# A change to a kernel

A Trainium2 kernel in raw Bass. Each change is traced through the code before it is run; then its result is given, and at the end why.

## The inputs

From the reference program:

~~~python
kernel_name = 'mk_gps_d4_gnn_r8_0fbc34'
~~~

The reference program's inputs, by name, type and shape:

~~~text
x: float32 [1250, 512]
src: int32 [20000]
dst: int32 [20000]
L0_gnn_W: float32 [512, 512]
L0_gnn_b: float32 [512]
L0_mix_ln1_g: float32 [2, 512]
L0_mix_ln1_b: float32 [2, 512]
L0_mix_ln2_g: float32 [2, 512]
L0_mix_ln2_b: float32 [2, 512]
L0_mix_Wq: float32 [2, 512, 512]
L0_mix_bq: float32 [2, 512]
L0_mix_Wk: float32 [2, 512, 512]
L0_mix_bk: float32 [2, 512]
L0_mix_Wv: float32 [2, 512, 512]
L0_mix_bv: float32 [2, 512]
L0_mix_Wo: float32 [2, 512, 512]
L0_mix_bo: float32 [2, 512]
L0_mix_proj: float32 [2, 256, 64]
L0_mix_W1: float32 [2, 512, 2048]
L0_mix_b1: float32 [2, 2048]
L0_mix_W2: float32 [2, 2048, 512]
L0_mix_b2: float32 [2, 512]
L0_ffn_gate_w: float32 [8, 512]
L0_ffn_w1: float32 [8, 512, 128]
L0_ffn_b1: float32 [8, 128]
L0_ffn_w2: float32 [8, 128, 512]
L0_ffn_b2: float32 [8, 512]
L0_ffn_sw1: float32 [512, 512]
L0_ffn_sb1: float32 [512]
L0_ffn_sw2: float32 [512, 512]
L0_ffn_sb2: float32 [512]
L1_gnn_W_l: float32 [512, 512]
L1_gnn_b_l: float32 [512]
L1_gnn_W_r: float32 [512, 512]
L1_gnn_gamma: float32 [512]
L1_gnn_beta: float32 [512]
L1_mix_norm_w: float32 [1, 1, 512]
L1_mix_w_qkv: float32 [512, 1536]
L1_mix_mem_kv: float32 [2, 8, 64, 8]
L1_mix_w_out: float32 [512, 512]
L1_mix_b_out: float32 [512]
L1_mix_out_norm_w: float32 [1, 1, 512]
L1_ffn_gw1: float32 [512, 256]
L1_ffn_gb1: float32 [256]
L1_ffn_gw2: float32 [256, 8]
L1_ffn_gb2: float32 [8]
L1_ffn_we1: float32 [8, 512, 1024]
L1_ffn_be1: float32 [8, 1024]
L1_ffn_we2: float32 [8, 1024, 512]
L1_ffn_be2: float32 [8, 512]
L2_gnn_W1: float32 [512, 512]
L2_gnn_b1: float32 [512]
L2_gnn_W2: float32 [512, 512]
L2_gnn_b2: float32 [512]
L2_mix_Wqkv: float32 [1536, 512]
L2_mix_Wout: float32 [512, 512]
L2_mix_bout: float32 [512]
L2_ffn_gate_w: float32 [512, 8]
L2_ffn_w1: float32 [8, 512, 256]
L2_ffn_w2: float32 [8, 256, 256]
L2_ffn_w3: float32 [8, 256, 512]
L2_ffn_n1: float32 [8, 256]
L2_ffn_n2: float32 [8, 256]
L3_gnn_W: float32 [512, 512]
L3_gnn_b: float32 [512]
L3_mix_W_v: float32 [512, 512]
L3_mix_W_theta: float32 [512, 512]
L3_ffn_gate_w: float32 [8, 512]
L3_ffn_w1: float32 [8, 512, 256]
L3_ffn_b1: float32 [8, 256]
L3_ffn_w2: float32 [8, 256, 512]
L3_ffn_b2: float32 [8, 512]
~~~

## The kernel

This version passes the check below. Parts that the changes do not touch are left out, as marked.

~~~python
from contextlib import ExitStack
import concourse.bass as bass
from concourse import mybir
from concourse.alu_op_type import AluOpType as ALU
ACT = mybir.ActivationFunctionType
F32 = mybir.dt.float32
F16 = mybir.dt.float16
I32 = mybir.dt.int32
AX_X = mybir.AxisListType.X
N = 1250
D = 512
T = 10
R = N // T
# ... lines 14 to 19 left out
HEADS, DH, NBF = 8, 64, 256
NE = 8
DA = DH + 1
UNIT_SLOTS = 2
RAW_SLOTS = 2
ROW_SLOTS = 2
STAGES = 3
WEIGHT_SCALE = 256.0
WS = 1.0 / WEIGHT_SCALE
# ... lines 29 to 56 left out
ROWS = ["L0gb", "bv0", "bo0", "b20", "bv1", "bo1", "b21", "E0", "L0sb2", "L1bout", "L1onw", "gb2", "E1",
# ... lines 58 to 62 left out
TILES = (2 * N + NE * (B - 1)) // B
PICK = 1280
RING_SLOTS = {1: 7, 2: 5, 3: 7}
L2_COLS, L3_COLS = 2560, 2048
ROUTED_AFTER = {1: 39, 2: 45, 3: 46}
STAGED = 4
TILE_ROWS = 6
FIRST_LOADS = {1: 4, 2: 2, 3: 2}
Q1, Q2, Q3 = NE * 4 * KC, NE * L2_COLS // D, NE * L3_COLS // D
SPLIT_AFTER = {4: 8, 5: 8, 16: 8, 17: 8}
SPLIT_AFTER.update({u: 1 for u in [6, 7, 8, 9, 10, 11] + [18, 19, 20, 21, 22, 23, 24, 25, 26, 27, 28, 29]})
assert KC * sum(SPLIT_AFTER.values()) == Q1 + Q2 + Q3
PARTITION_CUTS = [(0, 112), (112, R)]
SEL = 9
PART_ROWS = 72
# ... lines 78 to 84 stand in the diff
    with ctx:
        def sb(name, shape, dt=F32):
            return ctx.enter_context(nc.sbuf_tensor(name, shape, dt))
        sems = {}
        def sem(name):
            if name not in sems:
                sems[name] = ctx.enter_context(nc.semaphore(name))
            return sems[name]
        X = sb("X", [128, T * D])
        ARENA_WIDTHS = [T * D, T * D, KC * N, T * HEADS * DA, KC * N + 2]
        ARENA = sb("ARENA", [128, sum(ARENA_WIDTHS)])
        M, YT, Q, Y, K = (ARENA[:, sum(ARENA_WIDTHS[:i]):sum(ARENA_WIDTHS[:i + 1])] for i in range(5))
        AT = sb("AT", [128, T * N])
# ... lines 98 to 102 left out
        proj = sb("proj", [128, 2, 2 * NBF])
        ident = sb("ident", [128, 128])
        ones = sb("ones", [128, 128])
        tmp = sb("tmp", [128, STAGES, D])
# ... lines 107 to 125 left out
        PS = [ctx.enter_context(nc.psum_tensor(f"ps{i}", [128, 512], F32)) for i in range(8)]
        RING = {"act": [0, 1, 2], "dve": [3, 4, 5], "both": [6, 7]}
        COLUMN_RINGS = ["act", "dve", "act", "dve"]
        A_BANKS = [[0, 1, 2], [3, 4, 5]]
        def nat(buf, t, a=0, b=D):
            return buf[0:R, t * D + a:t * D + b]
        def tr(buf, k, t0, nt, p=128):
# ... lines 133 to 142 left out
        def stack(h, t0, nt, p0=0, p1=128):
# ... lines 144 to 267 left out
        w_tab = proj[:, 0, 320:320 + TILES]
# ... lines 269 to 284 left out
        slot_sb, slot_z = K[:, 4800:4827], K[:, 4854:4881]
# ... lines 286 to 290 left out
        ring3 = [ARENA[:, i * L3_COLS:(i + 1) * L3_COLS].bitcast(F16) for i in range(RING_SLOTS[3])]
# ... lines 292 to 295 left out
        tile_y = [Y[:, 4096 + i * D:4096 + (i + 1) * D] for i in range(2)]
        h1_rows, h2_rows, s_rows = ([Y[:, 2048 + 512 * j + 256 * i:2304 + 512 * j + 256 * i] for i in range(2)] for j in range(3))
        a_T = [Y[:, 3584 + 256 * i:3840 + 256 * i].bitcast(F16).rearrange("p (h k n) -> p h k n", h=2, k=2) for i in range(2)]
        s_T = [ARENA[:, 12800 + 256 * i:13056 + 256 * i].bitcast(F16).rearrange("p (h k n) -> p h k n", h=2, k=2) for i in range(2)]
        a_rows = [ARENA[:, 13312 + 256 * i:13568 + 256 * i] for i in range(3)]
# ... lines 301 to 313 stand in the diff
        column_banks = []
        row_pos = []
        row_release = []
        class Tally:
            def __init__(self):
                self.seen, self.sent, self.last = {}, {}, None
            def more(self, name, n=1):
                self.seen[name] = self.seen.get(name, 0) + n
                return self.seen[name]
            def one(self, name):
                self.sent[name] = self.sent.get(name, 0) + 1
                self.last = (name, self.sent[name])
                return 1
            def latest(self):
                return sem(self.last[0]), self.last[1]
# ... lines 329 to 339 stand in the diff
            for t0, nt in CH:
                eng.wait_ge(sem("result"), t0 + nt)
                eng.dma_start(out[t0 * R:(t0 + nt) * R, :].rearrange("(t p) d -> p t d", p=R)[p0:p1],
                              X[p0:p1, t0 * D:(t0 + nt) * D].rearrange("p (t d) -> p t d", t=nt)).then_inc(sem("out_stored"), 16)
        block = ctx.enter_context(nc.Block())
        @block.tensor
        def _(pe):
            s = Tally()
            given = {r: [] for r in RING}
            promised = {}
            def left(ring):
                log = given[ring]
                if len(log) < len(RING[ring]):
                    return sem("ident"), 1
                before, value = log[len(log) - len(RING[ring])]
                return sem(before), value
            def bank(ring, name):
                log = given[ring]
                promised[name] = promised.get(name, 0) + 1
                log.append((name, promised[name]))
                return PS[RING[ring][(len(log) - 1) % len(RING[ring])]]
            def loaded():
                return sem("quarter_split"), KC * (len(unit_release) + 1)
            def unit():
                u = len(unit_release)
                unit_release.append(None)
                slot = units[:, u % UNIT_SLOTS, :]
# ... lines 367 to 446 left out
                    ins.then_inc(sem("filled_dve"), 1)
# ... lines 448 to 469 left out
                    pe.matmul(banks[dt][0:R, :], at_sel[first][:, dt * R:(dt + 1) * R], x_sel[first], start=False, stop=True).then_inc(sem("filled_dve"), 1)
# ... lines 471 to 493 left out
            pe.wait_ge(sem("ident"), s.more("ident", 1))
# ... lines 495 to 507 left out
            ins.then_inc(sem("filled_dve"), 1)
# ... lines 509 to 514 left out
            ins.then_inc(sem("filled_dve"), 1)
# ... lines 516 to 573 left out
                ins.then_inc(sem("filled_dve"), 1)
# ... lines 575 to 593 left out
                    ins.then_inc(sem("filled_dve"), 1)
# ... lines 595 to 612 left out
                ins.then_inc(sem("filled_dve"), 1)
            for dep in range(2):
# ... lines 615 to 621 left out
                else:
                    gemm_T([(w, "YT", 0)], "heads", by_chunk=True, lows=[first + 4, first + 8, first + 16],
                           after=lambda i_bank: normed_columns(2) if i_bank == 3 else None)
# ... lines 625 to 644 left out
                        pe.transpose(o[0:2, 0:R], kh[:, 2 * hp:2 * hp + 2], ident[0:R, 0:R]).then_inc(sem("filled_dve"), 1)
# ... lines 646 to 649 left out
                        pe.matmul(o[0:R, 0:2], ones[0:2, 0:R], dg2, start=True, stop=True).then_inc(sem("filled_dve"), 1)
# ... lines 651 to 656 left out
                        ins.then_inc(sem("filled_dve"), 1)
# ... lines 658 to 699 left out
                        ins.then_inc(sem("filled_dve"), 1)
# ... lines 701 to 715 left out
                gemm_N("K", lambda k, g: w[:, g, k, :], "residual", between=beside_tiles)
                free(u, "dve")
                normed_columns(1)
                for b in range(4):
# ... lines 720 to 722 left out
                    if b == 0:
                        gemm_T([(w, "YT", 0)], "hT", by_chunk=True, lows=[first + 4, first + 8, first + 16],
                               after=lambda i_bank: normed_columns(2) if i_bank == 3 else None)
# ... lines 726 to 750 left out
                gate_tiles(o, layer, 0, T).then_inc(sem("filled_dve"), 1)
# ... lines 752 to 767 left out
                gate_chunk(len(CH) - 1).then_inc(sem("filled_dve"), 1)
# ... lines 769 to 775 left out
                ins.then_inc(sem("filled_dve"), 1)
# ... lines 777 to 789 left out
                    pe.matmul(o[0:R, :], combT[:, t * R:(t + 1) * R], offset16[:, :], start=True, stop=True).then_inc(sem("filled_dve"), 1)
            def route():
                pe.wait_ge(sem("routing_consts"), 1)
                pe.wait_ge(sem("routing_step"), s.more("routing_step", 1))
# ... lines 794 to 800 left out
                ins.then_inc(sem("filled_dve"), 1)
            def slot_map():
                pe.wait_ge(sem("routing_step"), s.more("routing_step", 1))
# ... lines 804 to 807 left out
                ins.then_inc(sem("filled_dve"), 1)
            def slot_weights():
                pe.wait_ge(sem("routing_step"), s.more("routing_step", 1))
# ... lines 811 to 814 left out
                ins.then_inc(sem("filled_dve"), 1)
                weights_mapped.append(len(given["dve"]))
            def ring_unit(layer, tile, part=0):
                i = len(ring_uses)
                slot = sum(use[0] == layer for use in ring_uses) % RING_SLOTS[layer]
                ring_uses.append([layer, slot, tile, part, None])
                pe.wait_ge(sem(f"ring_loaded{slot}"), 16 * (ring_before(i) + 1))
# ... lines 822 to 824 left out
            def transposed_rows(g, ring):
                slot = g % TILE_ROWS
                pe.wait_ge(sem(f"rows_gathered{slot}"), s.more(f"rows_gathered{slot}", 16))
# ... lines 828 to 834 left out
            def routed_hidden(layer):
# ... lines 836 to 842 left out
                pe.wait_ge(sem("routing_step"), s.more("routing_step", 1))
                transposed_rows(0, "both")
                for g in range(TILES + 1):
# ... lines 846 to 863 left out
                    if g >= 1:
                        pe.wait_ge(sem("lo_T"), s.more("lo_T", halves))
                        pe.wait_ge(*left("dve"))
                        o = bank("dve", "tile_y")
                        expert_row(o, g - 1, False)
                        for b in range(halves):
# ... lines 870 to 872 left out
                            for i, (kk, gw, h) in enumerate(steps):
                                ins = pe.matmul(o[:, :], tile_H[(g - 1) % 2][:, h, b * KC + kk, :], w2[:, gw, kk, :],
# ... lines 875 to 880 stand in the diff
                    return max(2 * g, 1) if i == 0 else min(2 * g + 3, 2 * TILES)
                def rows_T(rows, signal):
# ... lines 883 to 885 left out
                    for kk in range(2):
                        ins = pe.transpose(o[:, kk * 128:(kk + 1) * 128], rows[:, kk * 128:(kk + 1) * 128], ident[:, :])
                    ins.then_inc(sem("filled_act"), 1)
                pe.wait_ge(sem("routing_step"), s.more("routing_step", 1))
                marks["act_banks"] = len(given["act"])
                transposed_rows(0, "act")
                for g in range(TILES + 2):
# ... lines 893 to 911 left out
                    if 1 <= g <= TILES:
# ... lines 913 to 917 left out
                        for i, (kk, gw, h) in enumerate(steps):
                            ins = pe.matmul(o[:, 0:256], a_T[(g - 1) % 2][:, h, kk, :], w2[:, gw, kk, :], start=(i == 0), stop=(i == len(steps) - 1))
                        ins.then_inc(sem("filled_act"), 1)
                    if g >= 2:
# ... lines 922 to 925 left out
                        o = bank("dve", "tile_y")
                        for i, (kk, gw, h) in enumerate(steps):
# ... lines 928 to 933 stand in the diff
                    u, w = unit()
# ... lines 935 to 1044 left out
                    ins.then_inc(sem("filled_dve"), 1)
# ... lines 1046 to 1069 left out
            route()
            slot_map()
# ... lines 1072 to 1077 stand in the diff
                    pe.wait_ge(sem("x_sel"), s.more("x_sel", 1))
# ... lines 1079 to 1085 stand in the diff
                for c in range(len(CH)):
                    pe.wait_ge(*left(ring))
                    columns[k].append(bank(ring, "agg"))
                for q in range(T):
# ... lines 1090 to 1093 left out
                    if k % 2 == 1 and q >= 4:
                        transposed_group(M, "normed", (k // 2 * 6 + q - 4) // KC, (k // 2 * 6 + q - 4) % KC)
# ... lines 1096 to 1101 stand in the diff
                    columns_rest(k)
            pe.wait_ge(sem("agg"), s.more("agg", 12))
# ... lines 1104 to 1115 left out
            route()
            slot_map()
# ... lines 1118 to 1125 stand in the diff
                if t in HS_GROUPS:
                    for k in range(KC):
# ... lines 1128 to 1133 left out
                for i, (k, g, h) in enumerate(steps):
                    ins = pe.matmul(o[0:R, :], th("K", h, k, t, 1), w[:, g, k, :], start=(i == 0), stop=(i == len(steps) - 1))
                ins.then_inc(sem("filled_dve"), 1)
# ... lines 1137 to 1167 left out
            ins.then_inc(sem("filled_dve"), 1)
# ... lines 1169 to 1196 left out
            slot_map()
# ... lines 1198 to 1203 stand in the diff
            s = Tally()
            def evac(ring, name, dst, width, func=ACT.Identity, bias=0.0, scale=1.0, p=128):
                act.wait_ge(sem(f"filled_{ring}"), s.more(f"filled_{ring}"))
                o = s.bank(ring)
                act.activation(dst, o[0:p, 0:width], func, bias=bias, scale=scale).then_inc(sem(name), s.one(name))
# ... lines 1209 to 1211 left out
            def evac_T(dst, name, func=ACT.Identity, bias=None, scale=WS):
                for k, (t0, nt) in STEPS["k"]:
                    evac("act", name, tr(dst, k, t0, nt), nt * R, func, bias(k) if bias else 0.0, scale)
            def staged(name, hi, width, func=ACT.Identity, bias=0.0, scale=1.0):
# ... lines 1216 to 1221 left out
                act.activation(hi, o[:, 0:width], func, bias=bias, scale=scale).then_inc(sem(name), s.one(name))
                lo_total[0] += 1
                lo_signal.append(lo_total[0])
            def evac_direct(dst, order="c", groups=None):
                for k, (t0, nt) in STEPS[order][slice(*groups)] if groups else STEPS[order]:
# ... lines 1227 to 1229 left out
                    act.activation(th(dst, 0, k, t0, nt), o[:, 0:nt * R], ACT.Identity).then_inc(sem("hi_D"), s.one("hi_D"))
            def evac_columns(k):
                for t0, nt in CH:
# ... lines 1233 to 1235 left out
                    act.activation(th("K", 0, k, t0, nt), o[:, 0:nt * R], ACT.Identity).then_inc(sem("hi_D"), s.one("hi_D"))
# ... lines 1237 to 1250 left out
            def square_rows(slots, tiles, beside=()):
                for t in tiles:
                    if t >= 3:
                        act.wait_ge(sem("squares_read"), s.seen["squares_read"] - 2)
                    act.wait_ge(sem("filled_dve"), s.more("filled_dve"))
                    act.activation(slots[t % 3], s.bank("dve")[0:R, :], ACT.Square, scale=NORM_SCALE).then_inc(sem("squares_of"), s.one("squares_of"))
# ... lines 1257 to 1330 left out
                    act.activation(dstv, o[0:R, 0:nt * R].rearrange("p (s d) -> p s d", s=nt), ACT.Copy).then_inc(sem("AT"), s.one("AT"))
# ... lines 1332 to 1442 left out
            def tile_hi(g, ring):
# ... lines 1444 to 1449 stand in the diff
                for g in range(TILES):
                    if g + 1 < TILES:
                        tile_hi(g + 1, "both")
                    act.wait_ge(sem(f"be1_loaded{g % 4}"), s.more(f"be1_loaded{g % 4}", 16))
                    if g >= 2:
                        act.wait_ge(sem("tile_y"), (layer - 1) * TILES + g - 1)
# ... lines 1456 to 1468 left out
            def routed_normed():
                def gelu_squares(rows, sums):
                    act.wait_ge(sem("filled_act"), s.more("filled_act"))
                    o = s.bank("act")
                    act.activation(rows, o[:, 0:256], ACT.Gelu, scale=WS).then_inc(sem("h_rows"), s.one("h_rows"))
                    act.wait_ge(*s.latest())
                    act.activation(sq_rows, rows, ACT.Square, accum_out=sums).then_inc(sem("ss"), s.one("ss"))
                def part_hi(parts):
                    act.wait_ge(sem("filled_act"), s.more("filled_act"))
                    o = s.bank("act")
                    act.activation(parts[:, 0, :, :].rearrange("p k n -> p (k n)"), o[:, 0:256], ACT.Identity).then_inc(sem("part_hi"), s.one("part_hi"))
                s.more("filled_both", TILES)
                tile_hi(0, "act")
                for g in range(TILES + 2):
# ... lines 1483 to 1490 left out
                    if g + 1 < TILES:
                        tile_hi(g + 1, "act")
                    if 1 <= g <= TILES:
# ... lines 1494 to 1499 stand in the diff
            norm_rows(0, X)
            for c in range(2):
                evac_direct("YT", groups=(4 * c, 4 * c + 3))
                norm_rows(c + 1, X)
# ... lines 1504 to 1514 left out
            for t in range(T):
                act.activation(tmp[0:R, 2, :], nat(M, t), ACT.Square, accum_out=small[0:R, 32 + t:33 + t]).then_inc(sem("act_step"), s.one("act_step"))
# ... lines 1517 to 1525 left out
            def batch_norm(k):
                if k == 0:
                    act.wait_ge(sem("bn_affine"), s.more("bn_affine", 1))
                act.activation(M[:, k * N:(k + 1) * N], M[:, k * N:(k + 1) * N], ACT.Relu,
                               bias=colsT[:, 4 + k:5 + k], scale=colsT[:, k:k + 1]).then_inc(sem("bn_relu"), s.one("bn_relu"))
            def linear_attention(layer):
                mem = layer == 1
                for t in range(T):
                    act.wait_ge(sem("qsub"), s.more("qsub", 1))
                    act.activation(tmp[0:R, t % 2, :], tmp[0:R, t % 2, :], ACT.Exp, scale=row_scale[:, t:t + 1] if mem else WS).then_inc(sem("qexp"), s.one("qexp"))
# ... lines 1536 to 1574 left out
            norm_rows(2, X)
            marks[1] = ("normed", s.sent["normed"])
            evac_direct("YT", groups=(7, 12))
            for k in range(2):
                for t0, nt in CH:
                    evac("act", "gateT", tr(Q, k, t0, nt), nt * R, ACT.Relu, col("L1gb1", k), WS)
            act.wait_ge(sem("gate_in"), s.more("gate_in", 1))
            act.activation(small_k(0), small_k(0), ACT.Exp).then_inc(sem("gate_exp"), s.one("gate_exp"))
# ... lines 1583 to 1589 stand in the diff
            for k in range(KC):
                evac_columns(k)
# ... lines 1592 to 1596 left out
            evac_direct("YT")
            act.wait_ge(sem("gate_in"), s.more("gate_in", 1))
# ... lines 1599 to 1604 stand in the diff
            evac_direct("K", groups=(4, 7))
            norm_rows(2, X, M)
            evac_direct("K", groups=(7, 12))
            for t in range(T):
                act.wait_ge(sem("hs"), s.more("hs", 1))
                act.activation(xs(0, t), nat(Y, t), ACT.Identity).then_inc(sem("xs_hi"), s.one("xs_hi"))
            evac("both", "x_sel", x_sel[0], D, p=SEL)
            for t in range(T):
                act.activation(rows16(0, t), nat(M, t), ACT.Identity).then_inc(sem("row_hi"), s.one("row_hi"))
            for part in range(2):
                for k in range(KC):
                    act.activation(sum_junk, th("K", part, k, 0, T), ACT.Identity, accum_out=column_sums[:, part * KC + k:part * KC + k + 1])                        .then_inc(sem("column_sums"), s.one("column_sums"))
# ... lines 1617 to 1620 left out
            for blocks in LOWER:
                act.wait_ge(sem("filled_act"), s.more("filled_act"))
                o = s.bank("act")
                for k, c in blocks:
                    ins = act.activation(square_part("Q", 0, k, 0, k * 128), o[:, c:c + k * 128], ACT.Identity)
                ins.then_inc(sem("lower_hi"), s.one("lower_hi"))
            for k in reversed(range(KC)):
                staged("G", square_part("YT", 0, k), D, scale=WS)
            for k in range(KC):
                staged("G", square_part("Y", 0, k), D, scale=1.0 / (GRAM_SCALE * N * float(D) ** 0.5))
            ln_root()
            evac_direct("YT")
# ... lines 1633 to 1639 stand in the diff
            s = Tally()
            tt, ts, stt = dve.tensor_tensor, dve.tensor_scalar, dve.scalar_tensor_tensor
# ... lines 1642 to 1650 left out
            def ln_tile(src, dst, name, t):
                dve.bn_stats(stats[0:R, t, :], nat(src, t)).then_inc(sem("dve_step"), s.one("dve_step"))
                for t0, nt in CH:
# ... lines 1654 to 1660 left out
                    dve.reciprocal(rstd[0:R, t0:t0 + nt], std[0:R, t0:t0 + nt]).then_inc(sem("dve_step"), s.one("dve_step"))
                    dve.wait_ge(*s.latest())
                    for i in range(t0, t0 + nt):
                        ts(nat(dst, i), nat(src, i), mv[0:R, i, 0:1], rstd[0:R, i:i + 1], ALU.subtract, ALU.mult).then_inc(sem(name), s.one(name))
# ... lines 1665 to 1668 left out
            def ln_scales(src, t, lows=(), normed=None):
                dve.bn_stats(stats[0:R, t, :], nat(src, t)).then_inc(sem("dve_step"), s.one("dve_step"))
                for t0, nt in CH:
# ... lines 1672 to 1680 left out
                    dve.reciprocal(rstd[0:R, t0:t0 + nt], std[0:R, t0:t0 + nt]).then_inc(sem("dve_step"), s.one("dve_step"))
                    dve.wait_ge(*s.latest())
                    stt(mv[0:R, t0:t0 + nt, 1], mv[0:R, t0:t0 + nt, 0], -1.0, rstd[0:R, t0:t0 + nt], ALU.mult, ALU.mult).then_inc(sem("ln_scales"), s.one("ln_scales"))
            staged = [0]
            def low_part(name, lo, hi, width):
                dve.wait_ge(sem(name), s.more(name))
                tt(lo, tmp[:, staged[0] % STAGES, 0:width], hi, ALU.subtract).then_inc(sem("lo_T"), s.one("lo_T"))
# ... lines 1688 to 1693 left out
                    dve.tensor_copy(th("YT", 0, k, t0, nt), wide).then_inc(sem("dve_step"), s.one("dve_step"))
                    dve.wait_ge(*s.latest())
                    tt(th("YT", 1, k, t0, nt), wide, th("YT", 0, k, t0, nt), ALU.subtract).then_inc(sem("lo_T"), s.one("lo_T"))
# ... lines 1697 to 1712 left out
                    dve.wait_ge(sem("filled_dve"), s.more("filled_dve"))
# ... lines 1714 to 1717 left out
                        tt(nat(dst, t), nat(dst, t), b, ALU.add).then_inc(sem("dve_step"), s.one("dve_step"))
# ... lines 1719 to 1736 left out
            dve.wait_ge(sem("iota"), s.more("iota", 1))
# ... lines 1738 to 1741 left out
                ins.then_inc(sem("dve_step"), s.one("dve_step"))
                dve.wait_ge(*s.latest())
            dve.wait_ge(sem("span_tables"), s.more("span_tables", 1))
            dve.wait_ge(sem("filled_dve"), s.more("filled_dve"))
            o = s.bank("dve")
            then(ts(reach, o[0:T, 0:EROWS], tile_from, None, ALU.is_ge))
            stt(reach, o[0:T, EROWS:2 * EROWS], tile_to, reach, ALU.is_lt, ALU.mult).then_inc(sem("read_dve"), s.one("read_dve"))
# ... lines 1749 to 1757 left out
            ts(span_len128, span_len, -ROUND, 128.0, ALU.add, ALU.mult).then_inc(sem("dve_step"), s.one("dve_step"))
# ... lines 1759 to 1768 left out
            dve.wait_ge(sem("filled_dve"), s.more("filled_dve"))
# ... lines 1770 to 1783 left out
            dve.wait_ge(sem("ident"), 1)
# ... lines 1785 to 1792 left out
            dve.wait_ge(sem("AT"), s.more("AT", 3 * T))
            b = row("L0gb")
            def evict_h(t):
                dve.wait_ge(sem("filled_dve"), s.more("filled_dve"))
# ... lines 1797 to 1822 left out
                    dve.wait_ge(sem("filled_dve"), s.more("filled_dve"))
                    o = s.bank("dve")
                    tt(sel_equal, o[0:R, 0:T].unsqueeze(2).to_broadcast([R, T, SEL]), sel_no.unsqueeze(1).to_broadcast([R, T, SEL]), ALU.is_equal).then_inc(sem("read_dve"), s.one("read_dve"))
# ... lines 1826 to 1841 left out
                dve.wait_ge(sem("filled_dve"), s.more("filled_dve"))
# ... lines 1843 to 1846 left out
                tt(nat(X, t), nat(X, t), v, ALU.add).then_inc(sem("dve_step"), s.one("dve_step"))
# ... lines 1848 to 1867 left out
                dve.wait_ge(sem("filled_dve"), s.more("filled_dve"))
# ... lines 1869 to 1888 left out
                    dve.wait_ge(sem("filled_dve"), s.more("filled_dve"))
# ... lines 1890 to 1908 left out
                        dve.tensor_reduce(kmx[0:R, h:h + 2], o[0:R, :].rearrange("p (h m) -> p h m", h=2), AX_X, ALU.max).then_inc(sem("dve_step"), s.one("dve_step"))
# ... lines 1910 to 1914 left out
                        dve.wait_ge(sem("filled_dve"), s.more("filled_dve"))
                        o = s.bank("dve")
                        dve.tensor_reduce(km2, o[0:2, 0:R], AX_X, ALU.max).then_inc(sem("read_dve"), s.one("read_dve"))
# ... lines 1918 to 1920 left out
                        dve.wait_ge(sem("filled_dve"), s.more("filled_dve"))
# ... lines 1922 to 1930 left out
                        dve.wait_ge(sem("filled_dve"), s.more("filled_dve"))
                        o = s.bank("dve")
                        ts(v_eps[:, heads, :].rearrange("p h c -> p (h c)"), o[0:DA, 0:4], 1e-4, None, ALU.mult).then_inc(sem("read_dve"), s.one("read_dve"))
# ... lines 1934 to 1955 left out
                        dve.tensor_reduce(kmx[0:R, h:h + 2], o[0:R, :].rearrange("p (h m) -> p h m", h=2), AX_X, ALU.max).then_inc(sem("dve_step"), s.one("dve_step"))
# ... lines 1957 to 1960 left out
                        dve.wait_ge(sem("filled_dve"), s.more("filled_dve"))
# ... lines 1962 to 2008 left out
            def ranks():
                def step(ins, name="dve_step"):
                    ins.then_inc(sem(name), s.one(name))
                    dve.wait_ge(*s.latest())
# ... lines 2013 to 2020 left out
                tt(slot_pos.rearrange("p (t e) -> p t e", e=NE), o[0:R, 0:T * NE].rearrange("p (t e) -> p t e", e=NE),
                   first_row[0:R].unsqueeze(1).to_broadcast([R, T, NE]), ALU.add).then_inc(sem("read_dve"), s.one("read_dve"))
# ... lines 2023 to 2041 left out
                def step(ins, name="dve_step"):
                    ins.then_inc(sem(name), s.one(name))
                    dve.wait_ge(*s.latest())
# ... lines 2045 to 2057 left out
            def expert_rows_in_parts(name):
                def step(ins, name="dve_step"):
                    ins.then_inc(sem(name), s.one(name))
                    dve.wait_ge(*s.latest())
                j = ROWS.index(name)
                dve.wait_ge(sem(f"row_loaded{j % ROW_SLOTS}"), 16 * (j // ROW_SLOTS + 1))
                slot = row_slots[:, j % ROW_SLOTS, :]
                step(ts(slot[0:40], slot[0:40], WEIGHT_SCALE, None, ALU.mult))
                step(dve.tensor_copy(expert_rows16[0:40, :], slot[0:40]))
                step(tt(expert_rows16[32:40, :], slot[32:40], expert_rows16[32:40, :], ALU.subtract))
            def expert_rows(name):
                def step(ins, name="dve_step"):
                    ins.then_inc(sem(name), s.one(name))
                    dve.wait_ge(*s.latest())
                row_free(name)
                step(ts(tile_row16, expert_of[0:40, :], row_expert[0:40, :], None, ALU.is_equal), "routing_step")
                dve.wait_ge(sem("filled_dve"), s.more("filled_dve"))
                o = s.bank("dve")
# ... lines 2076 to 2081 stand in the diff
                   ALU.subtract).then_inc(sem("tile_lo"), s.one("tile_lo"))
            def tile_out(layer, g):
                dve.wait_ge(sem("filled_dve"), s.more("filled_dve"))
# ... lines 2085 to 2091 stand in the diff
                tile_lo(0, s.bank("both"))
                for g in range(TILES + 1):
# ... lines 2094 to 2096 left out
                    if g < TILES:
                        for b in range(halves):
                            low_part("tile_h", tile_H[g % 2][:, 1, b * KC:b * KC + ocs, :].rearrange("p k n -> p (k n)"),
# ... lines 2100 to 2105 stand in the diff
                    return s.bank("act")
                def part_lo(parts, o):
                    dve.wait_ge(sem("part_hi"), s.more("part_hi"))
                    tt(parts[:, 1, :, :].rearrange("p k n -> p (k n)"), o[:, 0:256], parts[:, 0, :, :].rearrange("p k n -> p (k n)"),
                       ALU.subtract).then_inc(sem("part_lo"), s.one("part_lo"))
                scales = {}
                s.seen["filled_act"] = marks["act_banks"]
                tile_lo(0, next_act())
                for g in range(TILES + 2):
# ... lines 2115 to 2122 left out
                    if g < TILES:
                        dve.wait_ge(sem("filled_both"), s.more("filled_both"))
# ... lines 2125 to 2132 stand in the diff
                        stt(s_rows[(g - 1) % 2], h2_rows[(g - 1) % 2], rms2[(g - 1) % 2], scales[g - 1][:, 256:512], ALU.mult, ALU.mult)\
# ... lines 2134 to 2153 stand in the diff
                    x_low(normed, i)
# ... lines 2155 to 2157 left out
                def step(ins, name="dve_step"):
                    ins.then_inc(sem(name), s.one(name))
                    dve.wait_ge(*s.latest())
# ... lines 2161 to 2509 left out
        def _(pool):
            pool.memset(ident[:, :], 0.0).then_inc(sem("pool_step"), 1)
            pool.wait_ge(sem("pool_step"), 1)
            pool.affine_select(out=ident[:, :], in_=ident[:, :], compare_op=ALU.not_equal, fill=1.0, base=0,
                               pattern=[[-1, 128]], channel_multiplier=1).then_inc(sem("ident"), 1)
# ... lines 2515 to 2537 left out
            def split_quarter(hi, lo, name, gain=1.0):
# ... lines 2539 to 2545 left out
                pool.tensor_tensor(lo, r, hi, ALU.subtract).then_inc(sem(name), 1)
                step[0] += 2
                quarter[0] += 1
            def routing_constants():
# ... lines 2550 to 2565 left out
                for p in (0, 32):
                    pool.iota(row_expert[p:p + NE, :], pattern=[[1, 1]], base=0, channel_multiplier=1, allow_small_or_imprecise_dtypes=True).then_inc(sem("pool_step"), 1)
                    step[0] += 1
                    pool.wait_ge(sem("pool_step"), step[0])
                pool.affine_select(out=tri8, in_=tri8, compare_op=ALU.is_gt, fill=0.0, base=0, pattern=[[1, NE], [-1, NE]],
                                   channel_multiplier=0).then_inc(sem("routing_consts"), 1)
# ... lines 2572 to 2576 left out
            def routed_experts(layer):
# ... lines 2578 to 2584 left out
                def scatter(g):
                    pool.wait_ge(sem("tile_y"), (layer - 1) * TILES + g + 1)
                    pool.indirect_dma_start(picks_d, bass.IndirectOffsetOnAxis(ap=pick_i[:, g:g + 1], axis=0), tile_y[g % 2], None)\
                        .then_inc(sem(f"picks_stored{g % 2}"), 16)
                def rms(sums, out, signal, name):
                    pool.wait_ge(sem(signal), ps.more(signal))
                    pool_step(pool.tensor_scalar(mean_sq, sums, 1.0 / (256 * WS * WS), 1e-6 / (WS * WS), ALU.mult, ALU.add))
                    pool.tensor_tensor(out, mean_sq, neg_half, ALU.pow).then_inc(sem(name), 1)
                    pool.wait_ge(sem(name), ps.one(name) and ps.sent[name])
                pool.wait_ge(sem("slots"), layer)
# ... lines 2595 to 2600 stand in the diff
                        rms(ss1[g % 2], rms1[g % 2], "ss", "rms")
# ... lines 2602 to 2608 stand in the diff
            for u in range(N_UNITS):
# ... lines 2610 to 2635 left out
        def _(sp):
            sp.dma_start(edges_i[0], src_in.rearrange("(r c) -> r c", r=EROWS)).then_inc(sem("edges_loaded"), 16)
            sp.dma_start(edges_i[1], dst_in.rearrange("(r c) -> r c", r=EROWS)).then_inc(sem("edges_loaded"), 16)
            for p0, p1 in PARTITION_CUTS:
                sp.dma_start(X[p0:p1, :].rearrange("p (t d) -> p t d", t=T), x_in.rearrange("(t p) d -> p t d", p=R)[p0:p1]).then_inc(sem("x_loaded"), 16)
            sp.dma_start(cols[:, :], cols_in[:, :]).then_inc(sem("cols_loaded"), 16)
            def load_row(j):
                name, slot = ROWS[j], row_slots[:, j % ROW_SLOTS, :]
                if j >= ROW_SLOTS:
                    sp.wait_ge(sem(row_release[j - ROW_SLOTS][0]), row_release[j - ROW_SLOTS][1])
                if name[0] == "E":
                    sp.dma_start(slot[0:40, :], eb_in[int(name[1])]).then_inc(sem(f"row_loaded{j % ROW_SLOTS}"), 16)
                elif name == "gb2":
                    sp.dma_start(slot[0:R, 0:NE], gb2_in.partition_broadcast(R)).then_inc(sem(f"row_loaded{j % ROW_SLOTS}"), 16)
# ... lines 2650 to 2752 left out
def _layout(a):
# ... lines 2754 to 2804 left out
    proj = a["L0_mix_proj"].transpose(0, 2, 1)
# ... lines 2806 to 2821 left out
~~~

## The check

Each version is built for the chip and then run in the instruction-level simulator with its race detector on. The run must end, and the outputs must be finite and agree with the reference within bounds. A version can fail by a data race, a semaphore race, a deadlock, NaN or inf, wrong values, a read of memory that it has not written, or a refusal by the build. The simulator fills memory that was never written with NaN and refuses most reads of bytes that still belong to an earlier tile.

## Change 1, to the kernel above

~~~diff
--- before.py
+++ after.py
@@ -78,7 +78,12 @@
 MAX16 = 2048
 ADJ_STORES, ADJ_LOADS = 3 * len(PARTITION_CUTS) + 1, 2 * len(PARTITION_CUTS) + 1
 AT_END, ALO_END, SEL_END, XSEL_END = T * N // 2, T * N // 2 + N // 2, T * N // 2 + N // 2 + 80, T * N // 2 + N // 2 + 80 + D // 2
-PICK_CHUNKS = [(0, 2), (2, 4), (6, 4)]
+PICK_CHUNKS = [(0, 3), (3, 2), (5, 5)]
+KEPT = [TILES - 2, TILES - 1]
+FIRST_HALF = T // 2
+MAPS_AT = 20
+SUMMED_BY_DVE = {1: 3, 2: 3, 3: 5}
+SECOND_HALF_AT = {1: 6144, 2: 5120, 3: 0}
 HS_GROUPS = {2: 1, 4: 2}
 def build(nc, x_in, src_in, dst_in, units_in, moe_in, be1_in, cols_in, rows_in, eb_in, gb2_in, proj_in, out):
     ctx = ExitStack()
@@ -301,13 +306,24 @@
         sq_rows = ARENA[:, 14080:14336]
         ss1, ss2, rms1, rms2 = ([ARENA[:, 14400 + 2 * j + i:14401 + 2 * j + i] for i in range(2)] for j in range(4))
         mean_sq = ARENA[:, 14408:14409]
-        back = [YT[:, :], ARENA[:, 2 * T * D:3 * T * D]]
+        kept_w = proj[:, 0, 436:438]
+        kept_y = [tile_y[g % 2].bitcast(F16).rearrange("p (h n) -> p h n", h=2) for g in KEPT]
+        token_iota = K[:, 2048:2048 + N // 2].bitcast(F16)
+        token_maps = {layer: [(tmp.rearrange("p i n -> p (i n)") if layer == 2 else K[:, 2673:2673 + N])[:, i * N // 2:(i + 1) * N // 2].bitcast(F16) for i in range(2)]
+                      for layer in (1, 2, 3)}
+        def back(layer, k, t, n=1, p0=0, p1=R):
+            if t < FIRST_HALF:
+                a = XSEL_END + (k * FIRST_HALF + t) * D
+                return AT[p0:p1, a:a + n * D]
+            a = SECOND_HALF_AT[layer] + (k * FIRST_HALF + t - FIRST_HALF) * D
+            return ARENA[p0:p1, a:a + n * D]
+        kept_banks = {}
         unit_release = []
         ring_uses = []
         def ring_before(i):
             return sum(ring_uses[j][1] == ring_uses[i][1] for j in range(i))
         def pick_stores(layer, g):
-            return (layer - 1) * (TILES - TILES // 2 if g % 2 == 0 else TILES // 2) + g // 2 + 1
+            return (layer - 1) * sum(i % 2 == g % 2 for i in range(TILES - len(KEPT))) + g // 2 + 1
         marks = {}
         weights_mapped = []
         direct_banks = []
@@ -329,11 +345,16 @@
             def bank(self, ring):
                 return PS[RING[ring][(self.seen[f"filled_{ring}"] - 1) % len(RING[ring])]]
         def load_picks(eng, layer, k):
-            for g in (TILES - 2, TILES - 1):
+            for g in (KEPT[0] - 2, KEPT[0] - 1):
                 eng.wait_ge(sem(f"picks_stored{g % 2}"), 16 * pick_stores(layer, g))
             for c, (t0, nt) in enumerate(PICK_CHUNKS):
+                if t0 == FIRST_HALF:
+                    width = L2_COLS if layer == 2 else 2048
+                    for slot in range(SECOND_HALF_AT[layer] // width, (SECOND_HALF_AT[layer] + 2 * FIRST_HALF * D - 1) // width + 1):
+                        last = [use[4] for use in ring_uses if use[0] == layer and use[1] == slot][-1]
+                        eng.wait_ge(sem(last[0]), last[1])
                 for p0, p1 in PARTITION_CUTS:
-                    eng.dma_start(back[k][p0:p1, t0 * D:(t0 + nt) * D].rearrange("p (t d) -> p t d", t=nt),
+                    eng.dma_start(back(layer, k, t0, nt, p0, p1).rearrange("p (t d) -> p t d", t=nt),
                                   picks_d[k * PICK:k * PICK + N, :].rearrange("(p t) d -> p t d", t=T)[p0:p1, t0:t0 + nt, :])\
                         .then_inc(sem(f"picks_back{c}"), 16)
         def store_result(eng, p0, p1):
@@ -875,6 +896,25 @@
                                                 start=False, stop=(b == halves - 1 and i == len(steps) - 1))
                             ring_free(u, "dve")
                         ins.then_inc(sem("filled_dve"), 1)
+                        kept_banks[layer, g - 1] = len(given["dve"])
+            def token_sums(layer, tiles):
+                if 0 in tiles:
+                    pe.wait_ge(sem("routing_step"), s.more("routing_step", 1))
+                    pe.wait_ge(sem("tile_y"), layer * TILES)
+                for t in tiles:
+                    by_dve = t < SUMMED_BY_DVE[layer]
+                    if not by_dve:
+                        chunk = [c for c, (t0, _) in enumerate(PICK_CHUNKS) if t0 <= t][-1]
+                        pe.wait_ge(sem(f"picks_back{chunk}"), 16 * 2 * len(PARTITION_CUTS) * layer)
+                    pe.wait_ge(*left("dve"))
+                    o = bank("dve", "result" if layer == 3 else "read_dve")
+                    for i in range(2):
+                        for h in range(2):
+                            ins = pe.matmul(o[0:R, :], token_maps[layer][i][:, t * R:(t + 1) * R], kept_y[i][:, h, :], start=(i == 0 and h == 0), stop=(by_dve and i == 1 and h == 1))
+                    if not by_dve:
+                        for k in range(2):
+                            ins = pe.matmul(o[0:R, :], ident[0:R, 0:R], back(layer, k, t), start=False, stop=(k == 1))
+                    ins.then_inc(sem("filled_dve"), 1)
             def routed_normed():
                 taken = {}
                 def part_los(g, i):
@@ -928,6 +968,7 @@
                             ins = pe.matmul(o[:, :], s_T[(g - 2) % 2][:, h, kk, :], w3[:, gw, kk, :], start=(i == 0), stop=(i == len(steps) - 1))
                         ring_free(u, "dve")
                         ins.then_inc(sem("filled_dve"), 1)
+                        kept_banks[2, g - 2] = len(given["dve"])
             def experts(n_units, per_unit, name="read_dve", biases=None, gate=None):
                 for b in range(n_units):
                     pe.wait_ge(*loaded())
@@ -1072,6 +1113,7 @@
             uses_row()
             slot_weights()
             routed_hidden(1)
+            token_sums(1, range(0, 7))
             columns = []
             def columns_rest(k):
                 if k == 0:
@@ -1079,7 +1121,7 @@
                 for c, (t0, nt) in enumerate(CH):
                     pe.matmul(columns[k][c][:, 0:nt * R], x_sel[0][:, k * 128:(k + 1) * 128], at_sel[0][:, t0 * R:(t0 + nt) * R], start=False, stop=True)\
                         .then_inc(sem(f"filled_{COLUMN_RINGS[k]}"), 1)
-            marks["column_banks"] = len(given["dve"])
+            marks["column_banks"] = len(given["dve"]) + 3
             for k in range(KC):
                 ring = COLUMN_RINGS[k]
                 columns.append([])
@@ -1096,6 +1138,8 @@
                     for part in range(2):
                         for c, (t0, nt) in enumerate(CH):
                             pe.matmul(columns[k][c][:, 0:nt * R], xs(part, q)[:, k * 128:(k + 1) * 128], at(q, t0 * R, (t0 + nt) * R), start=(q == 0 and part == 0), stop=False)
+                    if k == 0 and q < 3:
+                        token_sums(1, [7 + q])
                 if k == 0:
                     select_x()
                 else:
@@ -1118,8 +1162,10 @@
             uses_row()
             slot_weights()
             routed_normed()
+            token_sums(2, range(0, 7))
             for k in range(KC):
                 transposed_group(M, "normed", 0, k)
+            token_sums(2, range(7, T))
             pe.wait_ge(*loaded())
             u, w = unit()
             for t in range(T):
@@ -1198,6 +1244,7 @@
             uses_row()
             slot_weights()
             routed_hidden(3)
+            token_sums(3, range(T))
             assert len(unit_release) == N_UNITS and len(row_pos) == len(ROWS)
         @block.scalar
         def _(act):
@@ -1444,6 +1491,10 @@
                 act.wait_ge(sem(f"filled_{ring}"), s.more(f"filled_{ring}"))
                 o = s.bank(ring)
                 act.activation(tile_T[g % 2][:, 0, :, :].rearrange("p k n -> p (k n)"), o[:, :], ACT.Identity).then_inc(sem("tile_hi"), s.one("tile_hi"))
+            def kept_hi(layer, i):
+                act.wait_ge(sem("filled_dve"), kept_banks[layer, KEPT[i]])
+                o = PS[RING["dve"][(kept_banks[layer, KEPT[i]] - 1) % len(RING["dve"])]]
+                act.activation(kept_y[i][:, 0, :], o[:, :], ACT.Identity, scale=kept_w[:, i:i + 1]).then_inc(sem("tile_hi"), s.one("tile_hi"))
             def routed_hidden(layer, func):
                 halves, ocs, bias_at = (2, KC, 0) if layer == 1 else (1, 2, 0)
                 tile_hi(0, "both")
@@ -1494,6 +1545,8 @@
                         if g >= 3:
                             act.wait_ge(sem("s_rows"), g - 2)
                         gelu_squares(h2_rows[(g - 1) % 2], ss2[(g - 1) % 2])
+                    if g == TILES:
+                        kept_hi(2, 0)
             def combT_evac():
                 for t0, nt in CH:
                     evac("act", "combT", combT[:, t0 * R:(t0 + nt) * R], nt * R, p=PART_ROWS)
@@ -1583,7 +1636,9 @@
             act.wait_ge(sem("gate_in"), s.more("gate_in", 1))
             act.activation(GATE_D, GATE_D, ACT.Exp).then_inc(sem("gate_exp"), s.one("gate_exp"))
             routed_hidden(1, ACT.Gelu)
+            kept_hi(1, 0)
             load_picks(act, 1, 1)
+            kept_hi(1, 1)
             ln_root(M, split=True)
             s.seen["filled_dve"] = marks["column_banks"]
             evac("both", "x_sel", x_sel[0], D, p=SEL)
@@ -1599,6 +1654,7 @@
             act.activation(GATE_D, GATE_D, ACT.Exp).then_inc(sem("gate_exp"), s.one("gate_exp"))
             routed_normed()
             load_picks(act, 2, 1)
+            kept_hi(2, 1)
             norm_rows(0, X, M)
             evac_direct("K", groups=(0, 4))
             norm_rows(1, X, M)
@@ -1633,7 +1689,9 @@
             act.wait_ge(sem("gate_in"), s.more("gate_in", 1))
             act.activation(GATE_D, GATE_D, ACT.Exp).then_inc(sem("gate_exp"), s.one("gate_exp"))
             routed_hidden(3, ACT.Gelu_apprx_tanh)
+            kept_hi(3, 0)
             load_picks(act, 3, 1)
+            kept_hi(3, 1)
             store_result(act, *PARTITION_CUTS[1])
         @block.vector
         def _(dve):
@@ -2076,6 +2134,7 @@
                 step(stt(pick_i, o[:, 2 * TILES:3 * TILES], float(PICK), slot_sb, ALU.mult, ALU.add))
                 step(dve.tensor_copy(w_tab, o[:, 0:TILES]))
                 step(tt(w_tab, w_tab, o[:, TILES:2 * TILES], ALU.add), "read_dve")
+                step(ts(kept_w, w_tab[:, KEPT[0]:TILES], WS, None, ALU.mult))
             def tile_lo(g, o):
                 dve.wait_ge(sem("tile_hi"), s.more("tile_hi"))
                 tt(tile_T[g % 2][:, 1, :, :].rearrange("p k n -> p (k n)"), o[:, :], tile_T[g % 2][:, 0, :, :].rearrange("p k n -> p (k n)"),
@@ -2085,7 +2144,24 @@
                 o = s.bank("dve")
                 if g >= 2:
                     dve.wait_ge(sem(f"picks_stored{g % 2}"), 16 * pick_stores(layer, g - 2))
+                if g in KEPT:
+                    i = g - KEPT[0]
+                    dve.wait_ge(sem("tile_hi"), s.more("tile_hi"))
+                    stt(kept_y[i][:, 1, :], o[:, :], kept_w[:, i:i + 1], kept_y[i][:, 0, :], ALU.mult, ALU.subtract).then_inc(sem("tile_y"), s.one("tile_y"))
+                    return
                 ts(tile_y[g % 2], o[:, :], w_tab[:, g:g + 1], WS, ALU.mult, ALU.mult).then_inc(sem("tile_y"), s.one("tile_y"))
+            def token_columns(layer):
+                dve.wait_ge(sem("routing_consts"), 1 + layer)
+                for i, g in enumerate(KEPT):
+                    ins = ts(token_maps[layer][i], token_iota, slot_sb[:, g:g + 1], None, ALU.is_equal)
+                ins.then_inc(sem("routing_step"), s.one("routing_step"))
+            def early_picks(layer, tiles):
+                for t in tiles:
+                    chunk = [c for c, (t0, _) in enumerate(PICK_CHUNKS) if t0 <= t][-1]
+                    dve.wait_ge(sem(f"picks_back{chunk}"), 16 * 2 * len(PARTITION_CUTS) * layer)
+                    for k in range(2):
+                        tt(nat(X, t), nat(X, t), back(layer, k, t), ALU.add).then_inc(sem("dve_step"), s.one("dve_step"))
+                        dve.wait_ge(*s.latest())
             def routed_hidden(layer):
                 halves, ocs = (2, KC) if layer == 1 else (1, 2)
                 s.more("filled_both")
@@ -2100,6 +2176,12 @@
                                      tile_H[g % 2][:, 0, b * KC:b * KC + ocs, :].rearrange("p k n -> p (k n)"), ocs * B)
                     if g >= 1:
                         tile_out(layer, g - 1)
+                    if g == MAPS_AT:
+                        token_columns(layer)
+                    if g == TILES - 1 and layer == 1:
+                        early_picks(layer, range(SUMMED_BY_DVE[layer]))
+                if layer == 3:
+                    early_picks(layer, range(SUMMED_BY_DVE[layer]))
             def routed_normed():
                 def next_act():
                     s.more("filled_act")
@@ -2125,8 +2207,10 @@
                         scales[g] = s.bank("both")
                         dve.wait_ge(sem("rms"), s.more("rms"))
                         stt(a_rows[g % 3], h1_rows[g % 2], rms1[g % 2], scales[g][:, 0:256], ALU.mult, ALU.mult).then_inc(sem("a_rows"), s.one("a_rows"))
-                    if g >= 2:
+                    if g >= 2 and g != TILES:
                         tile_out(2, g - 2)
+                    if g == MAPS_AT:
+                        token_columns(2)
                     if 1 <= g <= TILES:
                         next_act()
                         dve.wait_ge(sem("rms"), s.more("rms"))
@@ -2134,20 +2218,17 @@
                             .then_inc(sem("dve_step"), s.one("dve_step"))
                         dve.wait_ge(*s.latest())
                         tt(s_rows[(g - 1) % 2], s_rows[(g - 1) % 2], a_rows[(g - 1) % 3], ALU.add).then_inc(sem("s_rows"), s.one("s_rows"))
+                    if g == TILES:
+                        tile_out(2, g - 2)
+                early_picks(2, range(SUMMED_BY_DVE[2]))
             def add_picks(layer, after=None, tiles=range(T)):
-                name = "dve_step" if after else "result"
-                for c, (t0, nt) in enumerate(PICK_CHUNKS):
-                    if t0 in tiles:
-                        dve.wait_ge(sem(f"picks_back{c}"), 16 * 2 * len(PARTITION_CUTS) * layer)
-                    for t in range(t0, t0 + nt):
-                        if t not in tiles:
-                            continue
-                        tt(nat(X, t), nat(X, t), nat(back[0], t), ALU.add).then_inc(sem("dve_step"), s.one("dve_step"))
+                name = "read_dve" if after else "result"
+                for t in tiles:
+                    dve.wait_ge(sem("filled_dve"), s.more("filled_dve"))
+                    tt(nat(X, t), nat(X, t), s.bank("dve")[0:R, :], ALU.add).then_inc(sem(name), s.one(name))
+                    if after:
                         dve.wait_ge(*s.latest())
-                        tt(nat(X, t), nat(X, t), nat(back[1], t), ALU.add).then_inc(sem(name), s.one(name))
-                        if after:
-                            dve.wait_ge(*s.latest())
-                            after(t)
+                        after(t)
             def ln_split(src, normed, t):
                 ln_scales(src, t, [3] if t == 7 else [6, 7] if t == T - 1 else [], normed)
                 for i in {4: [0], 5: [1], 6: [2], 8: [4, 5], 9: [8, 9]}.get(t, []):
@@ -2595,6 +2676,7 @@
                 pool.wait_ge(sem("rows_stored"), 16 * layer * len(CH) * len(PARTITION_CUTS))
                 for g in range(TILE_ROWS):
                     gather(g)
+                pool.iota(token_iota.rearrange("p (t r) -> p t r", r=R), pattern=[[1, T], [T, R]], base=0, channel_multiplier=0, allow_small_or_imprecise_dtypes=True).then_inc(sem("routing_consts"), 1)
                 lag = 2 if layer == 2 else 0
                 for g in range(TILES + lag):
                     if layer == 2 and g < TILES:
@@ -2602,7 +2684,8 @@
                     if layer == 2 and 1 <= g <= TILES:
                         rms(ss2[(g - 1) % 2], rms2[(g - 1) % 2], "ss", "rms")
                     if g >= lag:
-                        scatter(g - lag)
+                        if g - lag not in KEPT:
+                            scatter(g - lag)
                         if g - lag + TILE_ROWS < TILES:
                             gather(g - lag + TILE_ROWS)
             staged_n = 0
~~~

### Trace

1. Hunks, in order.
 - Constants: `PICK_CHUNKS` becomes (0,3),(3,2),(5,5); new `KEPT`, `MAPS_AT`, `SUMMED_BY_DVE`, `SECOND_HALF_AT`.
 - Names: `kept_w` in `proj`, `kept_y` over `tile_y`, `token_iota` and `token_maps` in `K` or `tmp`, `back` in `AT` and `ARENA`; `pick_stores` excludes the kept tiles.
 - `load_picks`: waits for tiles `KEPT[0]-2` and `KEPT[0]-1`, plus ring releases before the second half.
 - PE: `kept_banks`, `token_sums`, its calls, `column_banks` + 3.
 - ACT: `kept_hi` in all three layers.
 - DVE: `kept_w` written, kept branch in `tile_out`, `token_columns`, `early_picks`, `add_picks` from PSUM.
 - Pool: `iota` incrementing `routing_consts`; kept tiles are not scattered.

2. Sizes. B = 128 gives `TILES` = (2500 + 1016)//128 = 27, matching the 27 columns of `slot_sb`, so `KEPT` = [25, 26]. `kept_w` has 2 columns at 436..437, beyond `w_tab` at 320..346. `back` first half: `XSEL_END` = 6250 + 625 + 80 + 256 = 7211, plus 10 * 512 = 12331, inside 12500. No chunk crosses tile 5. `token_iota` is K 2048..2672, the maps are 2673..3922, and `slot_sb` starts at 4800. In layer 2 the maps take 1250 of the 1536 columns of `tmp`. Other tenants of those columns are in lines left out.

3. Does the token map select the right rows? `picks_d` is read as `(p t)`, row 10p + t. The iota pattern `[[1, T], [T, R]]` gives t + 10r at column t*R + r. Values up to 1249 are exact in fp16. The map is 128 slots by 125 tokens, and the matmul gives token rows by 512. The numbering agrees. The accumulation starts on i = 0, h = 0 and goes on with the fp32 identity products in the same bank.

4. Second half of `back`. Layer 1: 6144..11263, slots 3, 4, 5 of width 2048. Layer 2: 5120..10239, slots 2, 3 of width 2560. Layer 3: 0..5119, slots 0, 1, 2. The wait on `last[0], last[1]` covers the last use of exactly those slots. The tensor block is built first, so `ring_uses` is filled. Closed.

5. Counts. `picks_stored` gets tiles 0..24: 13 even, 12 odd per layer. `pick_stores(1, 23)` = 0 + 11 + 1 = 12; `pick_stores(1, 24)` = 13; `pick_stores(2, 24)` = 26. `picks_back` gets 2 loads of 2 cuts per layer, so 64 * layer. `routing_consts` is 1 after the constants and 1 + layer after each iota. All agree.

6. Banks. `token_sums` gives each bank the release name `read_dve` or `result`, and `add_picks` increments that name once per tile. In the layer 1 columns, k = 0 uses the act ring while tiles 7, 8, 9 take three dve banks before k = 1 does. `marks["column_banks"]` + 3 is therefore the right base for ACT.

7. Deadlock? Layer 1, DVE at g = 26: `tile_out(1, 25)` waits for `tile_hi`, the 28th increment. ACT gives 27 of them through `tile_hi(26)` and the 28th in `kept_hi(1, 0)`, which needs only `filled_dve` of tile 25. `early_picks` then needs chunk 0 of `picks_back`, whose ACT half is issued with no ring wait. The third chunk waits for PE's output of tile 24 and its first products of tile 26; both are done before ACT leaves its loop. `kept_hi(1, 1)` follows and DVE's `tile_out(26)` proceeds. In layer 2, `tile_out(2, 25)` moves behind `s_rows` at g = 27 and ACT's `kept_hi(2, 0)` stands at the end of its g = 27 trip. No cycle appears.

8. Who else touches the bytes that `kept_hi` writes? `kept_y[0]` is `tile_y[25 % 2]` = `tile_y[1]`; half h = 0 is its first 256 fp32 columns. Tile 23 used the same buffer: DVE wrote it and Pool's `scatter(23)` reads it by `indirect_dma_start(..., tile_y[g % 2], None)`, incrementing `picks_stored1`. DVE respects this: `tile_out(1, 25)` waits on `picks_stored1` ≥ 16 * 12 before writing. But the first writer is now ACT: `act.wait_ge(sem("filled_dve"), kept_banks[layer, KEPT[i]])`, then `act.activation(kept_y[i][:, 0, :], ...)`. Does that wait imply that scatter 23 has landed?

9. Chain for layer 1. PE's tile 25 output is issued at g = 26. It waits for `left("dve")`, which with three banks is `tile_y` of tile 22, and for `lo_T` of tile 25. DVE gives that `lo_T` at the start of g = 25, after `tile_out(23)`, whose own store wait was for tile 21. ACT's loop at g = 26 waits `tile_y` ≥ 25, so tile 24 is evacuated; `tile_out(24)` waited for the store of tile 22. Nothing here waits for store 23. Of the printed waits that cover it, DVE's in `tile_out(25)` is followed by no signal from DVE before its wait for ACT's `tile_hi` and so does not help ACT, and the one in `load_picks` stands after `kept_hi(1, 0)`.

10. Could Pool's program order close it? The gather of tile 26 follows the issue of `scatter(20)` only. Even an issued scatter is not a finished one: the Trainium skill's DMA page says that the guarantee is the completion semaphore reaching its full count. ACT lines 1456 to 1468 are left out; they belong to the unchanged loop, where the old code gave ACT no reason to wait for a scatter, as ACT never wrote `tile_y`. Nothing printed orders the two.

11. Layer 2: `kept_hi(2, 0)` at g = 27. PE's tile 25 output needs `s_rows` from DVE's g = 26, after `tile_out(2, 24)`, which waited for store 22. It also needs Pool's rms at g = 26, after `scatter(23)` was issued at g = 25. That is issue again, not completion. The same gap is open; layer 3 repeats layer 1.

12. The second kept tile: `kept_y[1]` is `tile_y[0]`, last read by scatter 24. `kept_hi(·, 1)` follows `load_picks` in each layer, which waits for both 23 and 24 on ACT. Closed. DVE's low half of tile 25 is closed by its own wait.

13. Maps against later writes. In layer 1 `evac_columns(0)` writes `K` only after `columns_rest(0)`, behind `token_sums(1, [9])` on PE; the skill states that matmuls complete in program order. Closed.

14. Weighing. Counts, sizes, banks and the hand-over order hold. One fault remains: ACT overwrites the first half of `tile_y[1]` with no wait for the DMA of tile 23 that reads it, first met in layer 1. In time the scatter likely finishes during tiles 24 and 25, so the values could survive, but a detector that follows ordering should report it. The forecast is a data race between ACT's write and the scatter's read, with doubt over the lines left out.

Verdict before the run: it fails with a data race (chance of passing: 30 in 100).

### Result

The version failed with a data race.

~~~text
RaceCondition: Single-core race (core 0)
WRITE(ARENA) without proper synchronization with prior op READ(ARENA) that updates picks_stored1 to 192, but this WRITE only waited on picks_stored1 >= 176. The prior op is SDMA packets on SWDGE queue 0 (qPoolDynamic) engines 0,1,2,3,4,5,6,7,8,9,10,11,12,13,14,15 (#50 on engine 0).
Prior Instruction I-33620 :  PL DMACopy out=[dt.float32@picks_d_set:[[512, 6016], [1, 512]]] in=[dt.float32@ARENA_set+19848:[[25442, 128], [1, 512]], dt.int32@proj_set+399:[[1024, 128], [1, 1]], R[Pool_last_index_33618]] queue=qPoolDynamic mode=Copy oob_is_err=True cce_op=AluOpType.bypass single_packet=False ant_dge_precooked=False  update:S[picks_stored1]+=16
Current Instruction I-22924 : ACT Activation wait:S[filled_dve]>=480 out=[dt.float16@ARENA_set+39696:[[50884, 128], [1, 512]]] in=[dt.float32@ps5_set:[[512, 128], [1, 512]], 0, dt.float32@proj_set+436:[[1024, 128], [1, 1]], 0] func=ActivationFunctionType.Identity  update:S[tile_hi]++1
~~~

## Trying a fix

Steps 8 to 11 found this fault. I-22924 is `kept_hi(1, 0)` on ACT, writing `tile_y[1]` (ARENA+19848 in fp32) while I-33620, `scatter(23)`, may still read it. ACT is known past `picks_stored1` 176; tile 23 needs 192. `kept_hi` must wait for that count itself.

~~~diff
--- before.py
+++ after.py
@@ -1494,4 +1494,5 @@
             def kept_hi(layer, i):
                 act.wait_ge(sem("filled_dve"), kept_banks[layer, KEPT[i]])
+                act.wait_ge(sem(f"picks_stored{KEPT[i] % 2}"), 16 * pick_stores(layer, KEPT[i] - 2))
                 o = PS[RING["dve"][(kept_banks[layer, KEPT[i]] - 1) % len(RING["dve"])]]
                 act.activation(kept_y[i][:, 0, :], o[:, :], ACT.Identity, scale=kept_w[:, i:i + 1]).then_inc(sem("tile_hi"), s.one("tile_hi"))
~~~

`pick_stores(1, 23)` is 12, so ACT waits for 192, the full count of tile 23's scatter, in layer 1 and for the matching counts later. The scatter needs only `tile_y` of tile 23, which DVE gives before it waits for `kept_hi`, so no cycle forms. The second kept tile's wait repeats the one in `load_picks`. The remaining risk is a second race hidden in columns of `K`, `tmp` or `AT` whose other users are left out. Chance of passing: 77 in 100.

The patched version passed the check.

The simulator run confirms that the race is gone and that no deadlock or second race shows; the patched version was not run on a chip. The wait cures the fault and gives up ACT's overlap of that write with `scatter(23)`. For tile 26 it repeats `load_picks`. "The scatter needs only `tile_y` of tile 23" is false in layer 2: Pool first passes `rms` at g = 25, which waits for `ss`. Nor must the wait stand in `kept_hi` itself: any order that puts ACT's write after the full count serves, as `load_picks` shows for tile 26.

## Why change 1 failed

The deciding rule is in the DMA page of the Trainium skill: only the full semaphore count shows that a DMA has finished. Before the change ACT wrote no `tile_y` in the printed lines; DVE was the writer, and its own wait in `tile_out` protected the buffer. A chip has the same unordered overwrite, and a late scatter would store corrupted rows in `picks_d`; whether timing exposes it is not run.

The trace in hindsight. Steps 8 and 9 decided it, and they hold. Step 10 leaned on ACT lines left out; the message settles that they hold no sufficient wait in layer 1. The trace found the same gap in layers 2 and 3; the message shows only layer 1, and those instances were not run separately, but the added wait covers them. The patched version's pass agrees with what steps 5 to 7 found on counts, banks and deadlock, as far as the simulator shows.

To carry over. When a change lets a second engine write part of a buffer that an earlier DMA still reads, check that this engine, before its own write, is ordered after the DMA's full completion count, since a wait on the other writer that comes later does not cover it.
